# A change to a kernel

A Trainium2 kernel in Tile for eight cores. Each change is traced through the code before it is run; then its result is given, and at the end why.

## The inputs

From the reference program:

~~~python
kernel_name = 'mk_pixart_resid_d1_seqx_r4_155dff'
~~~

The reference program's inputs, by name, type and shape, before any split over the cores:

~~~text
x: bfloat16 [16, 256, 256]
ctx_1024: bfloat16 [16, 256, 256]
condB_tau: bfloat16 [16]
fside_BxS2_0: bfloat16 [16, 256]
L0_xcond_Wq: bfloat16 [256, 256]
L0_xcond_bq: bfloat16 [256]
L0_xcond_Wk: bfloat16 [256, 256]
L0_xcond_bk: bfloat16 [256]
L0_xcond_Wv: bfloat16 [256, 256]
L0_xcond_bv: bfloat16 [256]
L0_xcond_Wo: bfloat16 [256, 256]
L0_xcond_bo: bfloat16 [256]
L0_ffn_proj_w: bfloat16 [8, 256]
L0_ffn_proj_b: bfloat16 [8]
L0_ffn_expert_bias: bfloat16 [8]
L0_ffn_fc1_w: bfloat16 [8, 512, 256]
L0_ffn_fc1_b: bfloat16 [8, 512]
L0_ffn_fc2_w: bfloat16 [8, 256, 512]
L0_ffn_fc2_b: bfloat16 [8, 256]
L0_ffn_sh1_w: bfloat16 [1024, 256]
L0_ffn_sh1_b: bfloat16 [1024]
L0_ffn_sh2_w: bfloat16 [256, 1024]
L0_ffn_sh2_b: bfloat16 [256]
~~~

## The kernel

This version passes the check below. Lines that stand in the diff are not repeated here, as marked.

~~~python
from concourse import mybir
import concourse.bass as bass
import concourse.tile as tile
from concourse.masks import make_identity
F32 = mybir.dt.float32
BF = mybir.dt.bfloat16
U32 = mybir.dt.uint32
AF = mybir.ActivationFunctionType
OP = mybir.AluOpType
AX = mybir.AxisListType
GROUPS = [list(range(8))]
ALL8 = ("core_a", "core_b", "hbm")
CAP = 1280
def input_shard_spec():
    return {
        "x": (ALL8, None, None),
        "ctx_1024": (ALL8, None, None),
        "condB_tau": (ALL8,),
        "fside_BxS2_0": (ALL8, None),
        "L0_ffn_fc1_w": (ALL8, None, None),
        "L0_ffn_fc2_w": (ALL8, None, None),
        "L0_ffn_sh1_w": (ALL8, None),
        "L0_ffn_sh2_w": (None, ALL8),
    }
def kernel(tc, ins, outs):
    nc = tc.nc
    out = outs[0]
    V, S, G, T = nc.vector, nc.scalar, nc.gpsimd, nc.tensor
    with (
        tc.tile_pool(name="const", bufs=1) as cp,
        tc.tile_pool(name="work", bufs=1) as wp,
        tc.tile_pool(name="rot", bufs=3) as rp,
        tc.tile_pool(name="small", bufs=4) as sp,
        tc.tile_pool(name="psb", bufs=2, space=bass.MemoryType.PSUM) as psb,
# ... lines 35 to 72 stand in the diff
        pb_b = bcast_load("pb_b", ins["L0_ffn_proj_b"][:], 8, nc.sync)
        eb_b = bcast_load("eb_b", ins["L0_ffn_expert_bias"][:], 8, nc.sync)
# ... lines 75 to 165 stand in the diff
            transpose_block(ps[:, k * 128:(k + 1) * 128], s1_nat[:, k * 128:(k + 1) * 128])
        for m in range(2):
            transpose_block(ps[:, 256 + m * 128:256 + (m + 1) * 128], s2_nat[:, m, :])
        V.tensor_copy(wmine[:, 0:512], ps[:])
        ps = pst.tile([128, 2, 512], BF, tag="tr")
        for m in range(4):
# ... lines 172 to 185 stand in the diff
            ic = cc.remote_dma_broadcast_einops(wf2[:], wmine[:, 1536:2560], remote_sem=cc.sems[2], repeat="R p f -> S p R f")
# ... lines 187 to 192 stand in the diff
            transpose_block(ps[:, k, :], pw_nat[:, k * 128:(k + 1) * 128])
# ... lines 194 to 249 stand in the diff
                T.matmul(psz[:, t, :], x2T[:, k, t * 128:(t + 1) * 128], pwT[:, k, :], start=(k == 0), stop=(k == 1))
        z = wp.tile([128, 4, 8], F32, name="z")
        V.tensor_tensor(out=z[:], in0=psz[:], in1=pb_b[:].unsqueeze(1).to_broadcast([128, 4, 8]), op=OP.add)
        th = wp.tile([128, 4, 8], F32, name="th")
        S.activation(th[:], z[:], AF.Tanh, scale=0.5)
        sg = wp.tile([128, 4, 8], F32, name="sg")
        V.scalar_tensor_tensor(out=sg[:], in0=th[:], scalar=0.5, in1=ebh[:].unsqueeze(1).to_broadcast([128, 4, 8]), op0=OP.mult, op1=OP.add)
        V.tensor_scalar(out=sg[:], in0=sg[:], scalar1=1e-12, scalar2=None, op0=OP.max)
        top = wp.tile([128, 4, 8], F32, name="top")
# ... lines 259 to 264 stand in the diff
        den = wp.tile([128, 4, 1], F32, name="den")
        V.tensor_tensor(out=den[:], in0=top[:, :, 0:1], in1=top[:, :, 1:2], op=OP.add)
# ... lines 267 to 293 stand in the diff
                V.tensor_reduce(out=cnt[:], in_=cmp_[:], axis=AX.X, op=OP.add)
            psc = pst.tile([128, 15], F32, tag="tr")
            T.matmul(psc[:], ones_f[:], cnt[:], start=True, stop=True)
            ge = sp.tile([128, 15], F32, tag="ge")
            nn = sp.tile([128, 1], F32, tag="nn")
            V.tensor_scalar(out=ge[:], in0=psc[:], scalar1=float(CAP), scalar2=0.0, op0=OP.is_ge, op1=OP.add, accum_out=nn[:])
            lo2 = sp.tile([128, 1], F32, tag="lo2")
            V.scalar_tensor_tensor(out=lo2[:], in0=nn[:], scalar=step, in1=lo[:], op0=OP.mult, op1=OP.add)
            lo = lo2
# ... lines 303 to 330 stand in the diff
                    m = 2 * m2 + i
                    for k in range(2):
                        T.matmul(ps[:, i, :], wf1[:, e, k * 512 + m * 128:k * 512 + (m + 1) * 128], x2T[:, k, :],
                                 start=(k == 0), stop=(k == 1))
# ... lines 335 to 364 stand in the diff
~~~

## The check

Each version is built for the chip and then run in the instruction-level simulator with its race detector on. The run must end, and the outputs must be finite and agree with the reference within bounds. A version can fail by a data race, a semaphore race, a deadlock, NaN or inf, wrong values, a read of memory that it has not written, or a refusal by the build. The simulator fills memory that was never written with NaN and refuses most reads of bytes that still belong to an earlier tile. Tile gives a tile its slot at its first write; tiles of one tag take their slots in the order in which the code first writes them, while other ready work may be reordered; a deadlock over slots is found when the kernel is built.

## Change 1, to the kernel above

~~~diff
--- before.py
+++ after.py
@@ -35,38 +35,57 @@
         tc.tile_pool(name="psa", bufs=2, space=bass.MemoryType.PSUM) as psa,
         tc.tile_pool(name="pst", bufs=2, space=bass.MemoryType.PSUM) as pst,
     ):
+        ident = cp.tile([128, 128], BF, name="ident")
+        make_identity(nc, ident[:])
+        wT = {}
+        for n in "kq":
+            wT[n] = wp.tile([128, 2, 16, 32], BF, name=f"w{n}T")
+            V.memset(wT[n][:].rearrange("p a b c -> p (a b c)").bitcast(F32), 0.0)
+        eps = cp.tile([128, 1], F32, name="eps")
+        V.memset(eps[:], 1e-5)
+        nhalf = cp.tile([128, 2], F32, name="nhalf")
+        V.memset(nhalf[:], -0.5)
+        warm = cp.tile([128, 1], F32, name="warm")
+        S.activation(warm[:], eps[:], AF.Ln, bias=eps[:])
         x_sb = wp.tile([128, 4, 256], BF, name="x_sb")
         c_sb = wp.tile([128, 4, 256], BF, name="c_sb")
-        nc.sync.dma_start(out=c_sb[:], in_=ins["ctx_1024"][:, :, :].rearrange("b (t p) d -> p (b t) d", p=128))
-        nc.scalar.dma_start(out=x_sb[:], in_=ins["x"][:, :, :].rearrange("b (t p) d -> p (b t) d", p=128))
-        w_nat = {}
-        for i, n in enumerate(["k", "v", "q", "o"]):
-            w_nat[n] = wp.tile([128, 2, 256], BF, name=f"w{n}_nat")
-            eng = nc.sync if i % 2 == 0 else nc.scalar
+        w_nat = {n: wp.tile([128, 2, 256], BF, name=f"w{n}_nat") for n in "kvqo"}
+        def load_w(n, eng):
             eng.dma_start(out=w_nat[n][:], in_=ins[f"L0_xcond_W{n}"][:, :].rearrange("(t p) d -> p t d", p=128))
+        def load_rows(dst, src, eng):
+            for b in range(2):
+                eng.dma_start(out=dst[:, 2 * b:2 * b + 2, :], in_=src[b, :, :].rearrange("(t p) d -> p t d", p=128))
+        xv, cv = ins["x"], ins["ctx_1024"]
+        nc.sync.dma_start(out=x_sb[:, 0:2, :], in_=xv[0, :, :].rearrange("(t p) d -> p t d", p=128))
+        nc.scalar.dma_start(out=c_sb[:, 0:2, :], in_=cv[0, :, :].rearrange("(t p) d -> p t d", p=128))
+        load_w("k", nc.sync)
+        load_w("q", nc.scalar)
+        load_w("v", nc.sync)
+        nc.scalar.dma_start(out=c_sb[:, 2:4, :], in_=cv[1, :, :].rearrange("(t p) d -> p t d", p=128))
+        nc.sync.dma_start(out=x_sb[:, 2:4, :], in_=xv[1, :, :].rearrange("(t p) d -> p t d", p=128))
         bias_nat = wp.tile([96, 128], BF, name="bias_nat")
-        G.memset(bias_nat[:], 0.0)
-        G.memset(bias_nat[:].rearrange("r (j d) -> r j d", d=32)[32:36, :, 16:17], 1.0)
+        V.memset(bias_nat[:].bitcast(F32), 0.0)
         bn4 = bias_nat[:].rearrange("r (j d) -> r j d", d=32)
         G.dma_start(out=bn4[0:4, :, 0:16], in_=ins["L0_xcond_bq"][:].rearrange("(g j d) -> g j d", j=4, d=16))
         G.dma_start(out=bn4[32:36, :, 0:16], in_=ins["L0_xcond_bk"][:].rearrange("(g j d) -> g j d", j=4, d=16))
         G.dma_start(out=bias_nat[4:8, :], in_=ins["fside_BxS2_0"][:, :].rearrange("b (t p) -> (b t) p", p=128))
-        G.dma_start(out=bias_nat[8:16, :], in_=ins["L0_ffn_sh1_b"][:].rearrange("(m p) -> m p", p=128))
-        G.dma_start(out=bias_nat[64:96, :], in_=ins["L0_ffn_fc1_b"][:, :].rearrange("e (m p) -> (e m) p", p=128))
         def bcast_load(name, src, n, eng, parts=128):
             t = wp.tile([parts, n], BF, name=name)
             eng.dma_start(out=t[:], in_=src.unsqueeze(0).to_broadcast([parts, n]))
             return t
-        tau_b = bcast_load("tau_b", ins["condB_tau"][:], 2, nc.sync)
+        tau_b = bcast_load("tau_b", ins["condB_tau"][:], 2, G)
         bv_b = bcast_load("bv_b", ins["L0_xcond_bv"][:], 256, nc.sync)
+        G.dma_start(out=bias_nat[8:16, :], in_=ins["L0_ffn_sh1_b"][:].rearrange("(m p) -> m p", p=128))
+        G.dma_start(out=bias_nat[64:96, :], in_=ins["L0_ffn_fc1_b"][:, :].rearrange("e (m p) -> (e m) p", p=128))
         f1_nat = wp.tile([128, 4, 256], BF, name="f1_nat")
         f2_nat = wp.tile([128, 2, 512], BF, name="f2_nat")
         s1_nat = wp.tile([128, 256], BF, name="s1_nat")
         s2_nat = wp.tile([128, 2, 128], BF, name="s2_nat")
+        nc.sync.dma_start(out=s1_nat[:], in_=ins["L0_ffn_sh1_w"][:, :])
+        nc.sync.dma_start(out=s2_nat[:], in_=ins["L0_ffn_sh2_w"][:, :].rearrange("(m p) c -> p m c", p=128))
         nc.sync.dma_start(out=f1_nat[:], in_=ins["L0_ffn_fc1_w"][0, :, :].rearrange("(m p) c -> p m c", p=128))
-        nc.sync.dma_start(out=s1_nat[:], in_=ins["L0_ffn_sh1_w"][:, :])
         nc.sync.dma_start(out=f2_nat[:], in_=ins["L0_ffn_fc2_w"][0, :, :].rearrange("(m p) c -> p m c", p=128))
-        nc.sync.dma_start(out=s2_nat[:], in_=ins["L0_ffn_sh2_w"][:, :].rearrange("(m p) c -> p m c", p=128))
+        load_w("o", nc.sync)
         bo_b = bcast_load("bo_b", ins["L0_xcond_bo"][:], 256, nc.sync)
         pw_nat = wp.tile([8, 256], BF, name="pw_nat")
         nc.sync.dma_start(out=pw_nat[:], in_=ins["L0_ffn_proj_w"][:, :])
@@ -75,91 +94,153 @@
         sb2_b = bcast_load("sb2_b", ins["L0_ffn_sh2_b"][:], 256, nc.sync)
         fb2 = wp.tile([8, 256], BF, name="fb2")
         nc.sync.dma_start(out=fb2[:], in_=ins["L0_ffn_fc2_b"][:, :])
-        ident = cp.tile([128, 128], BF, name="ident")
-        make_identity(nc, ident[:])
-        identf = cp.tile([128, 128], F32, name="identf")
-        V.tensor_copy(identf[:], ident[:])
-        ones_f = cp.tile([128, 128], BF, name="ones_f")
-        V.memset(ones_f[:], 1.0)
-        nhalf = cp.tile([128, 1], F32, name="nhalf")
-        G.memset(nhalf[:], -0.5)
-        iota8 = cp.tile([128, 8], F32, name="iota8")
-        G.iota(iota8[:], pattern=[[1, 8]], base=0, channel_multiplier=0, allow_small_or_imprecise_dtypes=True)
-        grid = cp.tile([128, 15], F32, name="grid")
-        G.iota(grid[:], pattern=[[1, 15]], base=1, channel_multiplier=0, allow_small_or_imprecise_dtypes=True)
-        def layernorm(src, dst):
-            st = sp.tile([128, 6], F32, tag="bnst")
-            mv = sp.tile([128, 2], F32, tag="bnmv")
-            rs = sp.tile([128, 1], F32, tag="bnrs")
-            V.bn_stats(st[:], src)
-            V.bn_aggr(mv[:], st[:])
-            G.tensor_scalar(out=rs[:], in0=mv[:, 1:2], scalar1=1e-5, scalar2=None, op0=OP.add)
-            G.tensor_tensor(out=rs[:], in0=rs[:], in1=nhalf[:], op=OP.pow)
-            V.tensor_scalar(out=dst, in0=src, scalar1=mv[:, 0:1], scalar2=rs[:], op0=OP.subtract, op1=OP.mult)
         def transpose_block(dst_psum, src):
             p = src.shape[0]
             T.transpose(dst_psum, src, ident[:p, :p])
-        wT = {}
-        for n in ["k", "v", "q", "o"]:
+        def stats(src, mv):
+            st = sp.tile([128, 6], F32, tag="bnst")
+            V.bn_stats(st[:], src)
+            V.bn_aggr(mv, st[:])
+        def prep_w(n):
             ps = pst.tile([128, 2, 2, 128], BF, tag="tr")
             for t in range(2):
                 for k in range(2):
                     transpose_block(ps[:, k, t, :], w_nat[n][:, t, k * 128:(k + 1) * 128])
             if n in "kq":
-                wt = wp.tile([128, 2, 16, 32], BF, name=f"w{n}T")
-                G.memset(wt[:], 0.0)
-                V.tensor_copy(wt[:, :, :, 0:16], ps[:].rearrange("p k t (h d) -> p k (t h) d", d=16))
+                V.tensor_copy(wT[n][:, :, :, 0:16], ps[:].rearrange("p k t (h d) -> p k (t h) d", d=16))
             else:
-                wt = wp.tile([128, 2, 256], BF, name=f"w{n}T")
-                V.tensor_copy(wt[:], ps[:].rearrange("p k t d -> p k (t d)"))
-            wT[n] = wt
-        psbias = pst.tile([128, 96], BF, tag="tr")
-        transpose_block(psbias[:], bias_nat[:])
-        bcol = cp.tile([128, 96], F32, name="bcol")
-        V.tensor_copy(bcol[:], psbias[:])
-        dcol = cp.tile([128, 4], F32, name="dcol")
-        V.tensor_scalar(out=dcol[:], in0=psbias[:, 4:8], scalar1=0.25, scalar2=None, op0=OP.mult)
-        tau4 = cp.tile([128, 2], F32, name="tau4")
-        V.tensor_scalar(out=tau4[:], in0=tau_b[:], scalar1=0.25, scalar2=None, op0=OP.mult)
+                wT[n] = wp.tile([128, 2, 256], BF, name=f"w{n}T")
+                V.tensor_copy(wT[n][:], ps[:].rearrange("p k t d -> p k (t d)"))
         cT = wp.tile([128, 2, 512], BF, name="cT")
-        ps = pst.tile([128, 2, 512], BF, tag="tr")
-        for t in range(4):
-            for k in range(2):
-                transpose_block(ps[:, k, t * 128:(t + 1) * 128], c_sb[:, t, k * 128:(k + 1) * 128])
-        S.copy(cT[:], ps[:])
+        xT = wp.tile([128, 2, 512], BF, name="xT")
         xn = wp.tile([128, 4, 256], BF, name="xn")
-        for t in range(4):
-            layernorm(x_sb[:, t, :], xn[:, t, :])
-        xT = wp.tile([128, 2, 512], BF, name="xT")
-        ps = pst.tile([128, 2, 512], BF, tag="tr")
-        for t in range(4):
-            for k in range(2):
-                transpose_block(ps[:, k, t * 128:(t + 1) * 128], xn[:, t, k * 128:(k + 1) * 128])
-        S.copy(xT[:], ps[:])
         qp = wp.tile([128, 4, 512], BF, name="qp")
         kp = wp.tile([128, 4, 512], BF, name="kp")
-        wk4 = wT["k"][:].rearrange("p k (g j) d -> p k g (j d)", j=4)
-        wq4 = wT["q"][:].rearrange("p k (g j) d -> p k g (j d)", j=4)
-        for g in range(4):
-            ps = psb.tile([128, 2, 512], F32, tag="big")
-            for k in range(2):
-                T.matmul(ps[:, 0, :], wk4[:, k, g, :], cT[:, k, :], start=(k == 0), stop=(k == 1))
-            for k in range(2):
-                T.matmul(ps[:, 1, :], wq4[:, k, g, :], xT[:, k, :], start=(k == 0), stop=(k == 1))
-            S.activation(kp[:, g, :], ps[:, 0, :], AF.Identity, bias=bcol[:, 32 + g:33 + g])
-            for b in range(2):
-                V.tensor_scalar(out=qp[:, g, b * 256:(b + 1) * 256], in0=ps[:, 1, b * 256:(b + 1) * 256],
-                                scalar1=bcol[:, g:g + 1], scalar2=tau4[:, b:b + 1], op0=OP.add, op1=OP.mult)
         va = wp.tile([128, 4, 16, 17], BF, name="va")
-        G.memset(va[:, :, :, 16:17], 1.0)
-        for t in range(4):
-            ps = pst.tile([128, 256], F32, tag="tr")
-            for k in range(2):
-                T.matmul(ps[:], cT[:, k, t * 128:(t + 1) * 128], wT["v"][:, k, :], start=(k == 0), stop=(k == 1))
-            V.tensor_tensor(out=va[:, t, :, 0:16], in0=ps[:].rearrange("p (h d) -> p h d", d=16),
-                            in1=bv_b[:].rearrange("p (h d) -> p h d", d=16), op=OP.add)
+        V.memset(va[:, :, :, 16:17], 1.0)
+        bcol = cp.tile([128, 96], F32, name="bcol")
+        dcol = cp.tile([128, 4], F32, name="dcol")
+        tau4 = cp.tile([128, 2], F32, name="tau4")
+        def transpose_rows(dst, src, b, eng):
+            ps = pst.tile([128, 2, 256], BF, tag="tr")
+            for i in range(2):
+                for k in range(2):
+                    transpose_block(ps[:, k, i * 128:(i + 1) * 128], src[:, 2 * b + i, k * 128:(k + 1) * 128])
+            (S.copy if eng == "s" else V.tensor_copy)(dst[:, :, b * 256:(b + 1) * 256], ps[:])
+        def ln1(b):
+            mv = sp.tile([128, 2, 2], F32, tag="mv1")
+            for i in range(2):
+                stats(x_sb[:, 2 * b + i, :], mv[:, i, :])
+            lg = sp.tile([128, 2], F32, tag="lg")
+            S.activation(lg[:], mv[:, :, 1], AF.Ln, bias=eps[:])
+            rs = sp.tile([128, 2], F32, tag="rs1")
+            S.activation(rs[:], lg[:], AF.Exp, scale=-0.5)
+            for i in range(2):
+                V.tensor_scalar(out=xn[:, 2 * b + i, :], in0=x_sb[:, 2 * b + i, :], scalar1=mv[:, i, 0:1], scalar2=rs[:, i:i + 1],
+                                op0=OP.subtract, op1=OP.mult)
+        def proj(b):
+            wk4 = wT["k"][:].rearrange("p k (g j) d -> p k g (j d)", j=4)
+            wq4 = wT["q"][:].rearrange("p k (g j) d -> p k g (j d)", j=4)
+            tk = slice(b * 256, (b + 1) * 256)
+            for g2 in range(2):
+                ps = psb.tile([128, 2, 2, 256], F32, tag="big")
+                for gi in range(2):
+                    g = 2 * g2 + gi
+                    for k in range(2):
+                        T.matmul(ps[:, 0, gi, :], wk4[:, k, g, :], cT[:, k, tk], start=(k == 0), stop=(k == 1))
+                for gi in range(2):
+                    g = 2 * g2 + gi
+                    for k in range(2):
+                        T.matmul(ps[:, 1, gi, :], wq4[:, k, g, :], xT[:, k, tk], start=(k == 0), stop=(k == 1))
+                for gi in range(2):
+                    g = 2 * g2 + gi
+                    S.activation(kp[:, g, tk], ps[:, 0, gi, :], AF.Identity, bias=bcol[:, 32 + g:33 + g])
+                    V.tensor_scalar(out=qp[:, g, tk], in0=ps[:, 1, gi, :],
+                                    scalar1=bcol[:, g:g + 1], scalar2=tau4[:, b:b + 1], op0=OP.add, op1=OP.mult)
+            for i in range(2):
+                t = 2 * b + i
+                ps = psa.tile([128, 256], F32, tag="av")
+                for k in range(2):
+                    T.matmul(ps[:], cT[:, k, t * 128:(t + 1) * 128], wT["v"][:, k, :], start=(k == 0), stop=(k == 1))
+                V.tensor_tensor(out=va[:, t, :, 0:16], in0=ps[:].rearrange("p (h d) -> p h d", d=16),
+                                in1=bv_b[:].rearrange("p (h d) -> p h d", d=16), op=OP.add)
+        def small_prep():
+            psbias = pst.tile([128, 96], BF, tag="tr")
+            transpose_block(psbias[:], bias_nat[:])
+            V.tensor_copy(bcol[:], psbias[:])
+            V.tensor_scalar(out=dcol[:], in0=bcol[:, 4:8], scalar1=0.25, scalar2=None, op0=OP.mult)
+            V.tensor_scalar(out=tau4[:], in0=tau_b[:], scalar1=0.25, scalar2=None, op0=OP.mult)
         xb = wp.tile([128, 4, 256], F32, name="xb")
-        G.tensor_tensor(out=xb[:], in0=x_sb[:], in1=bo_b[:].unsqueeze(1).to_broadcast([128, 4, 256]), op=OP.add)
+        x1 = wp.tile([128, 4, 256], F32, name="x1")
+        xn2 = wp.tile([128, 4, 256], BF, name="xn2")
+        x2T = wp.tile([128, 2, 512], BF, name="x2T")
+        av = {}
+        def attn_unit(b, jj, gg):
+            if (b, 0) not in av:
+                for qt in range(2):
+                    av[b, qt] = psa.tile([128, 16, 17], F32, tag="av", name=f"av{b}{qt}")
+            pT = []
+            for kt in range(2):
+                ps = psb.tile([128, 2, 512], F32, tag="big")
+                for gi in range(2):
+                    for ji in range(2):
+                        j, g = 2 * jj + ji, 2 * gg + gi
+                        T.matmul(ps[:, ji, gi * 256:(gi + 1) * 256],
+                                 kp[32 * j:32 * j + 32, g, b * 256 + kt * 128:b * 256 + (kt + 1) * 128],
+                                 qp[32 * j:32 * j + 32, g, b * 256:(b + 1) * 256], start=True, stop=True)
+                p = rp.tile([128, 2, 2, 256], BF, tag="pT", bufs=6)
+                S.activation(p[:].rearrange("p a b c -> p (a b c)"), ps[:].rearrange("p a b -> p (a b)"),
+                             AF.Exp, bias=dcol[:, b * 2 + kt:b * 2 + kt + 1])
+                pT.append(p)
+            for gi in range(2):
+                for ji in range(2):
+                    h = 4 * (2 * gg + gi) + 2 * jj + ji
+                    for qt in range(2):
+                        for kt in range(2):
+                            T.matmul(av[b, qt][:, h, :], pT[kt][:, ji, gi, qt * 128:(qt + 1) * 128],
+                                     va[:, b * 2 + kt, h, :], start=(kt == 0), stop=(kt == 1))
+        def attn_out(b):
+            oT = rp.tile([128, 2, 256], BF, tag="oT", bufs=2)
+            pso = pst.tile([128, 2, 256], BF, tag="tr")
+            for qt in range(2):
+                rc = sp.tile([128, 16], F32, tag="rc")
+                V.reciprocal(rc[:], av[b, qt][:, :, 16])
+                o = rp.tile([128, 16, 16], BF, tag="o", bufs=2)
+                V.tensor_tensor(out=o[:], in0=av[b, qt][:, :, 0:16], in1=rc[:].unsqueeze(2).to_broadcast([128, 16, 16]), op=OP.mult)
+                of = o[:].rearrange("p h d -> p (h d)")
+                for k in range(2):
+                    transpose_block(pso[:, k, qt * 128:(qt + 1) * 128], of[:, k * 128:(k + 1) * 128])
+                V.tensor_copy(oT[:, :, qt * 128:(qt + 1) * 128], pso[:, :, qt * 128:(qt + 1) * 128])
+            ps2 = pst.tile([128, 2, 256], BF, tag="tr")
+            for qt in range(2):
+                t = b * 2 + qt
+                ps = psa.tile([128, 256], F32, tag="av")
+                for k in range(2):
+                    T.matmul(ps[:], oT[:, k, qt * 128:(qt + 1) * 128], wT["o"][:, k, :], start=(k == 0), stop=(k == 1))
+                V.tensor_tensor(out=x1[:, t, :], in0=ps[:], in1=xb[:, t, :], op=OP.add)
+                mv = sp.tile([128, 2], F32, tag="mv2")
+                stats(x1[:, t, :], mv[:])
+                ve = sp.tile([128, 1], F32, tag="ve2")
+                V.tensor_scalar(out=ve[:], in0=mv[:, 1:2], scalar1=1e-5, scalar2=None, op0=OP.add)
+                rs = sp.tile([128, 1], F32, tag="rs2")
+                G.tensor_tensor(out=rs[:], in0=ve[:], in1=nhalf[:, 0:1], op=OP.pow)
+                V.tensor_scalar(out=xn2[:, t, :], in0=x1[:, t, :], scalar1=mv[:, 0:1], scalar2=rs[:], op0=OP.subtract, op1=OP.mult)
+                for k in range(2):
+                    transpose_block(ps2[:, k, qt * 128:(qt + 1) * 128], xn2[:, t, k * 128:(k + 1) * 128])
+                V.tensor_copy(x2T[:, :, t * 128:(t + 1) * 128], ps2[:, :, qt * 128:(qt + 1) * 128])
+        transpose_rows(cT, c_sb, 0, "s")
+        prep_w("k")
+        ln1(0)
+        prep_w("q")
+        transpose_rows(xT, xn, 0, "s")
+        small_prep()
+        prep_w("v")
+        proj(0)
+        attn_unit(0, 0, 0)
+        transpose_rows(cT, c_sb, 1, "v")
+        ln1(1)
+        transpose_rows(xT, xn, 1, "v")
+        attn_unit(0, 0, 1)
         wmine = wp.tile([128, 2560], BF, name="wmine")
         ps = pst.tile([128, 512], BF, tag="tr")
         for k in range(2):
@@ -172,14 +253,14 @@
             for k in range(2):
                 transpose_block(ps[:, k, m * 128:(m + 1) * 128], f1_nat[:, m, k * 128:(k + 1) * 128])
         V.tensor_copy(wmine[:, 512:1536], ps[:].rearrange("p k f -> p (k f)"))
+        wsh = wp.tile([128, 8, 512], BF, name="wsh")
+        wf1 = wp.tile([128, 8, 1024], BF, name="wf1")
+        wf2 = wp.tile([128, 8, 1024], BF, name="wf2")
         ps = pst.tile([128, 4, 256], BF, tag="tr")
         for m in range(4):
             for d in range(2):
                 transpose_block(ps[:, m, d * 128:(d + 1) * 128], f2_nat[:, d, m * 128:(m + 1) * 128])
         V.tensor_copy(wmine[:, 1536:2560], ps[:].rearrange("p k f -> p (k f)"))
-        wsh = wp.tile([128, 8, 512], BF, name="wsh")
-        wf1 = wp.tile([128, 8, 1024], BF, name="wf1")
-        wf2 = wp.tile([128, 8, 1024], BF, name="wf2")
         with tc.collective(replica_groups=GROUPS, shared_outs=[wsh[:], wf1[:], wf2[:]], sems=3) as cc:
             ia = cc.remote_dma_broadcast_einops(wsh[:], wmine[:, 0:512], remote_sem=cc.sems[0], repeat="R p f -> S p R f")
             ib = cc.remote_dma_broadcast_einops(wf1[:], wmine[:, 512:1536], remote_sem=cc.sems[1], repeat="R p f -> S p R f")
@@ -187,6 +268,10 @@
             cc.wait_inc(cc.sems[0], ia, acquire=[wsh[:]])
             cc.wait_inc(cc.sems[1], ib, acquire=[wf1[:]])
             cc.wait_inc(cc.sems[2], ic, acquire=[wf2[:]])
+        attn_unit(0, 1, 0)
+        proj(1)
+        attn_unit(0, 1, 1)
+        prep_w("o")
         pwT = cp.tile([128, 2, 8], BF, name="pwT")
         ps = pst.tile([128, 2, 8], BF, tag="tr")
         for k in range(2):
@@ -194,56 +279,43 @@
         V.tensor_copy(pwT[:], ps[:])
         ebh = cp.tile([128, 8], F32, name="ebh")
         V.tensor_scalar(out=ebh[:], in0=eb_b[:], scalar1=0.5, scalar2=None, op0=OP.add)
-        x1 = wp.tile([128, 4, 256], F32, name="x1")
-        xn2 = wp.tile([128, 4, 256], BF, name="xn2")
-        x2T = wp.tile([128, 2, 512], BF, name="x2T")
-        for b in range(2):
-            av = [psa.tile([128, 16, 17], F32, tag="av", name=f"av{b}{qt}") for qt in range(2)]
-            for jj in range(2):
-                for gg in range(2):
-                    pT = []
-                    for kt in range(2):
-                        ps = psb.tile([128, 2, 512], F32, tag="big")
-                        for gi in range(2):
-                            for ji in range(2):
-                                j, g = 2 * jj + ji, 2 * gg + gi
-                                T.matmul(ps[:, ji, gi * 256:(gi + 1) * 256],
-                                         kp[32 * j:32 * j + 32, g, b * 256 + kt * 128:b * 256 + (kt + 1) * 128],
-                                         qp[32 * j:32 * j + 32, g, b * 256:(b + 1) * 256], start=True, stop=True)
-                        p = rp.tile([128, 2, 2, 256], BF, tag="pT", bufs=6)
-                        S.activation(p[:].rearrange("p a b c -> p (a b c)"), ps[:].rearrange("p a b -> p (a b)"),
-                                     AF.Exp, bias=dcol[:, b * 2 + kt:b * 2 + kt + 1])
-                        pT.append(p)
-                    for gi in range(2):
-                        for ji in range(2):
-                            h = 4 * (2 * gg + gi) + 2 * jj + ji
-                            for qt in range(2):
-                                for kt in range(2):
-                                    T.matmul(av[qt][:, h, :], pT[kt][:, ji, gi, qt * 128:(qt + 1) * 128],
-                                             va[:, b * 2 + kt, h, :], start=(kt == 0), stop=(kt == 1))
-            oT = rp.tile([128, 2, 256], BF, tag="oT", bufs=2)
-            pso = pst.tile([128, 2, 256], BF, tag="tr")
-            for qt in range(2):
-                t = b * 2 + qt
-                rc = sp.tile([128, 16], F32, tag="rc")
-                V.reciprocal(rc[:], av[qt][:, :, 16])
-                o = rp.tile([128, 16, 16], BF, tag="o", bufs=2)
-                V.tensor_tensor(out=o[:], in0=av[qt][:, :, 0:16], in1=rc[:].unsqueeze(2).to_broadcast([128, 16, 16]), op=OP.mult)
-                of = o[:].rearrange("p h d -> p (h d)")
-                for k in range(2):
-                    transpose_block(pso[:, k, qt * 128:(qt + 1) * 128], of[:, k * 128:(k + 1) * 128])
-            V.tensor_copy(oT[:], pso[:])
-            ps2 = pst.tile([128, 2, 256], BF, tag="tr")
-            for qt in range(2):
-                t = b * 2 + qt
-                ps = psa.tile([128, 256], F32, tag="av")
-                for k in range(2):
-                    T.matmul(ps[:], oT[:, k, qt * 128:(qt + 1) * 128], wT["o"][:, k, :], start=(k == 0), stop=(k == 1))
-                V.tensor_tensor(out=x1[:, t, :], in0=ps[:], in1=xb[:, t, :], op=OP.add)
-                layernorm(x1[:, t, :], xn2[:, t, :])
-                for k in range(2):
-                    transpose_block(ps2[:, k, qt * 128:(qt + 1) * 128], xn2[:, t, k * 128:(k + 1) * 128])
-            V.tensor_copy(x2T[:, :, b * 256:(b + 1) * 256], ps2[:])
+        identf = cp.tile([128, 128], F32, name="identf")
+        G.tensor_copy(identf[:], ident[:])
+        ones_f = cp.tile([128, 128], BF, name="ones_f")
+        G.memset(ones_f[:], 1.0)
+        iota8 = cp.tile([128, 8], F32, name="iota8")
+        G.iota(iota8[:], pattern=[[1, 8]], base=0, channel_multiplier=0, allow_small_or_imprecise_dtypes=True)
+        grid = cp.tile([128, 15], F32, name="grid")
+        G.iota(grid[:], pattern=[[1, 15]], base=1, channel_multiplier=0, allow_small_or_imprecise_dtypes=True)
+        G.tensor_tensor(out=xb[:], in0=x_sb[:], in1=bo_b[:].unsqueeze(1).to_broadcast([128, 4, 256]), op=OP.add)
+        attn_unit(1, 0, 0)
+        attn_out(0)
+        attn_unit(1, 0, 1)
+        attn_unit(1, 1, 0)
+        attn_unit(1, 1, 1)
+        hs = wp.tile([128, 8, 512], BF, name="hs")
+        acc = wp.tile([128, 4, 256], F32, name="acc")
+        def shared1(b):
+            tk = slice(b * 256, (b + 1) * 256)
+            for m4 in range(2):
+                ps = psb.tile([128, 4, 256], F32, tag="big")
+                for i in range(4):
+                    m = 4 * m4 + i
+                    for k in range(2):
+                        T.matmul(ps[:, i, :], wsh[:, m, k * 128:(k + 1) * 128], x2T[:, k, tk], start=(k == 0), stop=(k == 1))
+                for i in range(4):
+                    m = 4 * m4 + i
+                    S.activation(hs[:, m, tk], ps[:, i, :], AF.Gelu, bias=bcol[:, 8 + m:9 + m])
+        def shared2(t):
+            G.tensor_tensor(out=x1[:, t, :], in0=x1[:, t, :], in1=sb2_b[:], op=OP.add)
+            ps = psa.tile([128, 256], F32, tag="av")
+            for m in range(8):
+                T.matmul(ps[:], hs[:, m, t * 128:(t + 1) * 128], wsh[:, m, 256:512], start=(m == 0), stop=(m == 7))
+            V.tensor_tensor(out=acc[:, t, :], in0=ps[:], in1=x1[:, t, :], op=OP.add)
+        shared1(0)
+        attn_out(1)
+        shared2(0)
+        shared2(1)
         psz = pst.tile([128, 4, 8], F32, tag="tr")
         for t in range(4):
             for k in range(2):
@@ -259,6 +331,7 @@
         idx = wp.tile([128, 4, 8], U32, name="idx")
         for t in range(4):
             V.max(out=top[:, t, :], in_=sg[:, t, :])
+        for t in range(4):
             V.max_index(out=idx[:, t, :], in_max=top[:, t, :], in_values=sg[:, t, :])
         idf = wp.tile([128, 4, 2], F32, name="idf")
         V.tensor_copy(idf[:], idx[:, :, 0:2])
@@ -267,27 +340,30 @@
         V.reciprocal(den[:], den[:])
         w2 = wp.tile([128, 4, 2], F32, name="w2")
         V.tensor_tensor(out=w2[:], in0=top[:, :, 0:2], in1=den[:].to_broadcast([128, 4, 2]), op=OP.mult)
-        oh = [wp.tile([128, 4, 8], F32, name=f"oh{i}") for i in range(2)]
-        for i in range(2):
-            V.tensor_tensor(out=oh[i][:], in0=iota8[:].unsqueeze(1).to_broadcast([128, 4, 8]),
-                            in1=idf[:, :, i:i + 1].to_broadcast([128, 4, 8]), op=OP.is_equal)
-            V.tensor_tensor(out=oh[i][:], in0=oh[i][:], in1=w2[:, :, i:i + 1].to_broadcast([128, 4, 8]), op=OP.mult)
-        wet = wp.tile([128, 8, 4], F32, name="wet")
-        V.tensor_tensor(out=wet[:], in0=oh[0][:].rearrange("p t e -> p e t"), in1=oh[1][:].rearrange("p t e -> p e t"), op=OP.add)
-        mine = wp.tile([128, 8, 4], F32, name="mine")
+        oh = wp.tile([128, 4, 8, 2], F32, name="oh")
+        V.tensor_tensor(out=oh[:], in0=iota8[:].unsqueeze(1).unsqueeze(3).to_broadcast([128, 4, 8, 2]),
+                        in1=idf[:].unsqueeze(2).to_broadcast([128, 4, 8, 2]), op=OP.is_equal)
+        V.tensor_tensor(out=oh[:], in0=oh[:], in1=w2[:].unsqueeze(2).to_broadcast([128, 4, 8, 2]), op=OP.mult)
+        wet = wp.tile([128, 4, 8], F32, name="wet")
+        V.tensor_tensor(out=wet[:], in0=oh[:, :, :, 0], in1=oh[:, :, :, 1], op=OP.add)
+        wtp = pst.tile([32, 128], F32, tag="tr")
+        T.transpose(wtp[:], wet[:].rearrange("p t e -> p e t"), identf[:])
+        wts = wp.tile([32, 128], F32, name="wts")
+        V.tensor_copy(wts[:], wtp[:])
+        mine = wp.tile([128, 32], F32, name="mine")
         thr = wp.tile([128, 8], F32, name="thr")
+        with tc.collective(replica_groups=GROUPS, shared_outs=[mine[:]], sems=1) as cc:
+            inc = cc.remote_dma_broadcast_einops(mine[:], wts[:], remote_sem=cc.sems[0], rearrange="R (S a) (b f) -> S (a b R) f", sizes=dict(a=4, b=4, f=32))
+            cc.wait_inc(cc.sems[0], inc, acquire=[mine[:]])
+        shared1(1)
         lo = wp.tile([128, 1], F32, name="lo")
-        with tc.collective(replica_groups=GROUPS, shared_outs=[mine[:]], sems=1) as cc:
-            inc = cc.remote_dma_broadcast_einops(mine[:], wet[:], remote_sem=cc.sems[0], rearrange="R p S f -> S p R f")
-            cc.wait_inc(cc.sems[0], inc, acquire=[mine[:]])
         V.memset(lo[:], 0.0)
-        mf = mine[:].rearrange("p r t -> p (r t)")
         for it in range(6):
             step = 16.0 ** -(it + 1)
             cand = sp.tile([128, 15], F32, tag="cand")
             V.tensor_scalar(out=cand[:], in0=grid[:], scalar1=step, scalar2=lo[:], op0=OP.mult, op1=OP.add)
             cmp_ = sp.tile([128, 15, 32], BF, tag="cmp")
-            V.tensor_tensor(out=cmp_[:], in0=mf.unsqueeze(1).to_broadcast([128, 15, 32]),
+            V.tensor_tensor(out=cmp_[:], in0=mine[:].unsqueeze(1).to_broadcast([128, 15, 32]),
                             in1=cand[:].unsqueeze(2).to_broadcast([128, 15, 32]), op=OP.is_ge)
             cnt = sp.tile([128, 15], BF, tag="cnt")
             with nc.allow_low_precision("counts up to 32 are exact"):
@@ -303,28 +379,8 @@
         with tc.collective(replica_groups=GROUPS, shared_outs=[thr[:]], sems=1) as cc:
             inc = cc.remote_dma_broadcast_einops(thr[:].unsqueeze(2), lo[:], remote_sem=cc.sems[0], repeat="R p f -> S p R f")
             cc.wait_inc(cc.sems[0], inc, acquire=[thr[:]])
-        kept = wp.tile([128, 8, 4], F32, name="kept")
-        V.tensor_tensor(out=kept[:], in0=wet[:], in1=thr[:].unsqueeze(2).to_broadcast([128, 8, 4]), op=OP.is_ge)
-        V.tensor_tensor(out=kept[:], in0=kept[:], in1=wet[:], op=OP.mult)
-        hs = wp.tile([128, 8, 512], BF, name="hs")
-        for m2 in range(4):
-            ps = psb.tile([128, 2, 512], F32, tag="big")
-            for i in range(2):
-                m = 2 * m2 + i
-                for k in range(2):
-                    T.matmul(ps[:, i, :], wsh[:, m, k * 128:(k + 1) * 128], x2T[:, k, :], start=(k == 0), stop=(k == 1))
-            for i in range(2):
-                m = 2 * m2 + i
-                S.activation(hs[:, m, :], ps[:, i, :], AF.Gelu, bias=bcol[:, 8 + m:9 + m])
-        acc = wp.tile([128, 4, 256], F32, name="acc")
-        V.tensor_tensor(out=x1[:], in0=x1[:], in1=sb2_b[:].unsqueeze(1).to_broadcast([128, 4, 256]), op=OP.add)
-        for t in range(4):
-            ps = psa.tile([128, 256], F32, tag="av")
-            for m in range(8):
-                T.matmul(ps[:], hs[:, m, t * 128:(t + 1) * 128], wsh[:, m, 256:512], start=(m == 0), stop=(m == 7))
-            V.tensor_tensor(out=acc[:, t, :], in0=ps[:], in1=x1[:, t, :], op=OP.add)
         he = [wp.tile([128, 4, 512], BF, name=f"he{e}") for e in range(8)]
-        for e in range(8):
+        def expert1(e):
             for m2 in range(2):
                 ps = psb.tile([128, 2, 512], F32, tag="big")
                 for i in range(2):
@@ -335,30 +391,36 @@
                 for i in range(2):
                     m = 2 * m2 + i
                     S.activation(he[e][:, m, :], ps[:, i, :], AF.Gelu, bias=bcol[:, 64 + e * 4 + m:65 + e * 4 + m])
+        shared2(2)
+        shared2(3)
+        for e in range(8):
+            expert1(e)
+        ktok = wp.tile([128, 4, 8], F32, name="ktok")
+        V.tensor_tensor(out=ktok[:], in0=wet[:], in1=thr[:].unsqueeze(1).to_broadcast([128, 4, 8]), op=OP.is_ge)
+        V.tensor_tensor(out=ktok[:], in0=ktok[:], in1=wet[:], op=OP.mult)
         wkT = wp.tile([8, 4, 128], BF, name="wkT")
         psw = pst.tile([8, 4, 128], F32, tag="tr")
-        ktok = wp.tile([128, 4, 8], F32, name="ktok")
-        V.tensor_copy(ktok[:], kept[:].rearrange("p e t -> p t e"))
         for t in range(4):
             T.transpose(psw[:, t, :], ktok[:, t, :], identf[:])
         V.tensor_copy(wkT[:], psw[:])
         ob = wp.tile([128, 4, 256], BF, name="ob")
-        every = wp.tile([128, 8, 4, 256], BF, name="every")
+        every = [wp.tile([128, 8, 256], BF, name=f"every{t}") for t in range(4)]
+        ov = out[:, :, :].rearrange("(r b) (h p) d -> p r (b h) d", b=2, p=128)
         for t in range(4):
             ps = psa.tile([128, 256], F32, tag="av")
             T.matmul(ps[:], wkT[:, t, :], fb2[:], start=True, stop=True)
             V.tensor_tensor(out=acc[:, t, :], in0=ps[:], in1=acc[:, t, :], op=OP.add)
-            for e in range(8):
-                ps = psa.tile([128, 256], F32, tag="av")
-                for m in range(4):
-                    T.matmul(ps[:], he[e][:, m, t * 128:(t + 1) * 128], wf2[:, e, m * 256:(m + 1) * 256], start=(m == 0), stop=(m == 3))
-                dst = acc[:, t, :] if e < 7 else ob[:, t, :]
-                V.scalar_tensor_tensor(out=dst, in0=ps[:], scalar=ktok[:, t, e:e + 1], in1=acc[:, t, :], op0=OP.mult, op1=OP.add)
-        ov = out[:, :, :].rearrange("(r b) (h p) d -> p r (b h) d", b=2, p=128)
-        for hf in range(2):
-            with tc.collective(replica_groups=GROUPS, shared_outs=[every[:]], sems=1) as cc:
-                inc = cc.remote_dma_broadcast_einops(every[:, :, 2 * hf:2 * hf + 2, :], ob[:, 2 * hf:2 * hf + 2, :], remote_sem=cc.sems[0], repeat="R p t f -> S p R t f")
-                cc.wait_inc(cc.sems[0], inc, acquire=[every[:]])
-            for b in range(2):
-                t = 2 * hf + b
-                (nc.sync if b == 0 else nc.scalar).dma_start(out=ov[:, :, t, :], in_=every[:, :, t, :])
+            for e2 in range(4):
+                ps = (psa if e2 % 2 else pst).tile([128, 2, 256], F32, tag="av" if e2 % 2 else "tr")
+                for i in range(2):
+                    e = 2 * e2 + i
+                    for m in range(4):
+                        T.matmul(ps[:, i, :], he[e][:, m, t * 128:(t + 1) * 128], wf2[:, e, m * 256:(m + 1) * 256], start=(m == 0), stop=(m == 3))
+                for i in range(2):
+                    e = 2 * e2 + i
+                    dst = acc[:, t, :] if e < 7 else ob[:, t, :]
+                    V.scalar_tensor_tensor(out=dst, in0=ps[:, i, :], scalar=ktok[:, t, e:e + 1], in1=acc[:, t, :], op0=OP.mult, op1=OP.add)
+            with tc.collective(replica_groups=GROUPS, shared_outs=[every[t][:]], sems=1) as cc:
+                inc = cc.remote_dma_broadcast_einops(every[t][:], ob[:, t, :], remote_sem=cc.sems[0], repeat="R p f -> S p R f")
+                cc.wait_inc(cc.sems[0], inc, acquire=[every[t][:]])
+            nc.sync.dma_start(out=ov[:, :, t, :], in_=every[t][:])
~~~

### Trace

1. Hunks in order.
 - Constants: `ident`, `eps`, `nhalf` [128,2], `warm`, and `wT["k"]`/`wT["q"]` zeroed through an F32 bitcast. Row loads are split by batch; the 1.0 memset of `bias_nat` is gone.
 - Helpers: `prep_w`, `transpose_rows`, `ln1` (Ln/Exp), `proj(b)`, `attn_unit`, `attn_out`. Tags "tr", "big", "av", "pT", "o", "rc".
 - Order: attention units, projections and the weight broadcast are interleaved. `shared1`/`shared2` are split by batch.
 - Routing: `oh` [128,4,8,2], `wet` [128,4,8], an F32 transpose to `wts` [32,128], and `mine` [128,32] through a new rearrange.
 - Tail: `expert1`, `ktok` direct from `wet`, `every` as four tiles, four output collectives, and the expert accumulators alternate between `psa` and `pst`.

2. Does losing the 1.0 in `bias_nat` change the scores? It sat in the K bias at d=16. On the Q side, d=16 has zero weights and zero bias, so `qp` is (0+0)*tau = 0 there and the product was 0 either way. The whole tile is still written: `V.memset(bias_nat[:].bitcast(F32), 0.0)` covers 96 x 64 words, before the DMAs into rows 0:4, 32:36, 4:8, 8:16 and 64:96.

3. Are `wT["k"]`/`wT["q"]` whole? The memset covers 1024 bf16 as 512 words, and `prep_w` then fills `[:, :, :, 0:16]`. `wT["v"]` comes from `prep_w("v")` before `proj(0)`, and `wT["o"]` from `prep_w("o")` before `attn_out(0)`. `bcol`, `dcol`, `tau4` come from `small_prep()` before `proj(0)`. `load_rows` is never called.

4. `ln1`: `mv[:, i, :]` gets mean and variance, `mv[:, :, 1]` goes to Ln with bias `eps`, and Exp with scale -0.5 gives (var+1e-5)^-0.5. That matches the removed pow. The Trainium skill, on ScalarE activation tables, places exp and ln in one shared set and gives exp an error far below bf16 resolution. `attn_out` keeps the pow on GpSimd with SBUF operands.

5. PSUM space: "big" is 4 KiB x 2 = 4 banks, "av" at most [128,2,256] F32 = 2 KiB x 2, "tr" at most 2 KiB x 2. That makes 8 banks, which fits.

6. Do two groups in one bank harm each other? In `proj`, `ps[:, 0, 0, :]` runs k=0,1 and ends before `ps[:, 0, 1, :]` starts. The Trainium skill's PSUM page says a starting matmul clears bits, not data, so the finished first group keeps its sums. `shared1` (two per bank) and the expert pairs (i=0 over m=0..3, then i=1) are the same. In `proj`, ScalarE reads bank 0 and VectorE bank 1. The score matmuls of row tiles ji=0 and ji=1 go to `ps[:, ji, ...]`, separate banks.

7. Slots of "av", 2 buffers, in first-write order: v0, v1 (`proj(0)`); av00, av01; v2, v3 (`proj(1)`); av10, av11; two `ps` of `attn_out(0)`; two of `attn_out(1)`; then `shared2`. `proj(1)` stands before `attn_unit(0, 1, 1)`, which still writes av00 and av01. Is that a cycle?
 v2 needs av00 or av01 released, hence `attn_out(0)`'s reciprocal and multiply, hence `attn_unit(0, 1, 1)`. That unit reads kp and qp columns 0:256 and va blocks t=0,1, all from `proj(0)` but for the ones column of `va`, which `V.memset(va[:, :, :, 16:17], 1.0)` writes earlier. `proj(1)` writes columns 256:512 and blocks t=2,3, so no bytes overlap.
 Its "big" tiles follow the two of `proj(1)`, which are released by the kp/qp evacuations and need no "av" slot. The "pT" tiles number 6 through `attn_unit(0, 1, 0)`, and the next reuse a slot after its AV matmuls. So the unit can be scheduled ahead of v2's matmuls, and the chain ends.

8. Second suspicion: `attn_out(0)`'s `ps` follows av10 and av11, which live until `attn_out(1)`, written later. Releasing av10/av11 needs units (1,0,0)..(1,1,1) and the `V.reciprocal` and multiply of `attn_out(1)`.
 The units need va t=2,3 (v2, v3, freed by their own evacuation), and "big" tiles that all precede those of `shared1(0)`. The multiply needs an "o" slot: o of batch 0 is freed by its transposes into `pso`, which need only "tr" slots after `prep_w("o")` and `pwT`. "rc" has 4 buffers.
 The later `pso` of batch 1 does come after `ps2` of batch 0, but av10/av11 are released by VectorE reads before any write to that `pso`. So `ps` of `attn_out(0)` gets its slot, then x1, `ps2`, `x2T`, `shared1(0)`. No cycle; it rests on ready VectorE work being hoisted over blocked work.

9. Could a collective sit within one of these chains? Both lie between the weight collective and the `mine` collective, so holding across either is not involved.

10. Inside `attn_out`, `pso` is written for qt=0, read by VectorE, then written for qt=1 in the same bank. One tile orders accesses to its bank between two engines, so there is no collision. `ps2` and `x2T` follow the same form.

11. `oh`: three free dims 4, 8, 2. in0 steps are 0,1,0 and in1 steps 2,0,1. The Trainium skill describes tensor_tensor as three 3-D patterns, with the partition taken apart, so the patterns fit. The index pair is distinct per token, and `oh[..., 0] + oh[..., 1]` gives the weight per expert.

12. `T.transpose(wtp[:], wet[:].rearrange("p t e -> p e t"), identf[:])`: 8 x 4 columns, steps 1 and 8, give 32 rows ordered e*4+t. Output and input are both F32. `identf` is written by GpSimd earlier. The builder's view of a 3-D input to a transpose is not shown.

13. The exchange `"R (S a) (b f) -> S (a b R) f"`, a=4, b=4, f=32: row S*4+t of sender R, columns b*32.., lands at partition t*32+b*8+R of core S. Tokens: 4 x 4 x 8 = 128 partitions, 32 each, all 4096 exactly once. First: t=0,b=0,R=0 at partition 0; middle: 2,1,3 at 75; last: 3,3,7 at 127. The count is a sum over all partitions and columns, so the permutation is harmless. The Trainium skill's DMA page warns of SBUF patterns stepping partitions in a later dim; here a and b merge to 16 partitions of step 8, yet how the helper lowers the pattern is not printed.

14. Threshold: `lo` counts expert S on core S, and `thr` column R is core R's threshold. `thr[:].unsqueeze(1)` broadcasts over t and matches `wet`'s e axis. `ktok` equals the old transposed `kept`.

15. Tail: `every[t]` is 8 x 256 x 2 = 4 KiB, four of them, as before. Each is its own shared output, received before its store; `ov[:, :, t, :]` is [128,8,256], the same shape. `acc[:, t, :]` is written by `shared2(t)` for t=0..3 before use; `ob` is written at e=7. `x1[:, t, :]` gains `sb2_b` on GpSimd from SBUF, after the statistics read it.

16. Forecast. No certain fault was met. The largest risk is the interleaved "av" order, closed by `V.tensor_tensor(out=o[:], in0=av[b, qt][:, :, 0:16], ...)`, which frees av10/av11 without any blocked PSUM slot. The riskiest new access is the remote write to `mine`, received by `cc.wait_inc(cc.sems[0], inc, acquire=[mine[:]])`. A slot deadlock at build, then a refusal of the new rearrange or 3-D transpose, are the remaining ways to fail. A pass is expected.

Verdict before the run: it passes the check (chance of passing: 73 in 100).

### Result

The version was refused by the build.

~~~text
AssertionError: matmul: the stationary operand (lhsT) lowers to [[32, 128], [1, 8], [8, 4]], which must be a [K, M] pattern with exactly one free dimension (got 3 dims including the partition dim); slice or rearrange lhsT so its free dims merge (the compiler back end: "RHS AP can only have one free dimension")
~~~

## Trying a fix

Step 12 found the access and left open how the builder treats it. In the message, `[32, 128]` is 128 partitions of 32 elements, `[1, 8]` is the e axis and `[8, 4]` the t axis of `wet[:].rearrange("p t e -> p e t")`. Steps 1 and 8 cannot merge, so `wet` must be stored e-major.

~~~diff
--- before.py
+++ after.py
@@ -345,8 +345,9 @@
                         in1=idf[:].unsqueeze(2).to_broadcast([128, 4, 8, 2]), op=OP.is_equal)
         V.tensor_tensor(out=oh[:], in0=oh[:], in1=w2[:].unsqueeze(2).to_broadcast([128, 4, 8, 2]), op=OP.mult)
-        wet = wp.tile([128, 4, 8], F32, name="wet")
-        V.tensor_tensor(out=wet[:], in0=oh[:, :, :, 0], in1=oh[:, :, :, 1], op=OP.add)
+        wet = wp.tile([128, 8, 4], F32, name="wet")
+        wte = wet[:].rearrange("p e t -> p t e")
+        V.tensor_tensor(out=wte, in0=oh[:, :, :, 0], in1=oh[:, :, :, 1], op=OP.add)
         wtp = pst.tile([32, 128], F32, tag="tr")
-        T.transpose(wtp[:], wet[:].rearrange("p t e -> p e t"), identf[:])
+        T.transpose(wtp[:], wet[:].rearrange("p e t -> p (e t)"), identf[:])
         wts = wp.tile([32, 128], F32, name="wts")
         V.tensor_copy(wts[:], wtp[:])
@@ -397,6 +398,6 @@
             expert1(e)
         ktok = wp.tile([128, 4, 8], F32, name="ktok")
-        V.tensor_tensor(out=ktok[:], in0=wet[:], in1=thr[:].unsqueeze(1).to_broadcast([128, 4, 8]), op=OP.is_ge)
-        V.tensor_tensor(out=ktok[:], in0=ktok[:], in1=wet[:], op=OP.mult)
+        V.tensor_tensor(out=ktok[:], in0=wte, in1=thr[:].unsqueeze(1).to_broadcast([128, 4, 8]), op=OP.is_ge)
+        V.tensor_tensor(out=ktok[:], in0=ktok[:], in1=wte, op=OP.mult)
         wkT = wp.tile([8, 4, 128], BF, name="wkT")
         psw = pst.tile([8, 4, 128], F32, tag="tr")
~~~

The stationary operand becomes one run of 32 elements, and the transposed rows keep the order e*4+t that the exchange expects. VectorE writes and reads `wte` with steps 1 and 4, as logical [128, 4, 8], so values and tile size stay the same. The refusal came before the exchange to `mine` and the slot order of "av" were proven. Those two may hide a second fault; a pass is more likely than not. Chance of passing: 66 in 100.

The patched version passed the check.

The run confirms that the merged operand builds and that the exchange to `mine` and the "av" order pass; it did not run on a chip. The patch cures the fault and keeps all of the change, with no added instruction. "must be stored e-major" is too strong: `"p t e -> p (t e)"` would merge as well, with rows t*8+e, if the exchange read `(a S)`. That form was not run.

## Why change 1 failed

Outside the DoubleRow modes, the free dims of a TensorE stationary operand must merge into exactly one; two of them, each of more than one element, merge only if the outer step equals the inner step times the inner count. The rule comes from the message, and the TensorE page of the Trainium skill makes a transpose a matmul with the data as one operand. Before the change `wet` was sent and read by VectorE for `kept`, never transposed; `ktok[:, t, :]` was.

On a chip. The build refuses this version, so no program exists and nothing reaches a chip.

The trace in hindsight. Step 12 computed the deciding fact, "8 x 4 columns, steps 1 and 8", then checked only row order, dtype and the earlier write of `identf`, and left the operand's legality open. Step 16 listed "a refusal of the new rearrange or 3-D transpose" as a remaining way to fail while forecasting a pass. The printed code gave a hint: the data operand of the other transposes is a whole two-dimensional tile or a plain column slice, or is first merged, as in `of = o[:].rearrange("p h d -> p (h d)")`.

Step 11 leaned on patterns fitting three dims for VectorE; that budget does not carry over to a TensorE stationary operand. Step 9 is false as stated: `attn_unit(0, 0, 0)` first writes av00 and av01 before the weight collective, and `attn_out(0)` releases them after it, so those slots are held across it. That does no harm here, because `cc.wait_inc` by default holds no engine and the later uses of av00 and av01 touch none of `wsh`, `wf1` and `wf2`.

The order arguments over "av" slots in steps 7 and 8 are borne out only in that the patched version, which keeps those lines, passed.

To carry over. When a change gives TensorE, outside the DoubleRow modes, a rearranged view as its stationary operand, be it the `lhsT` of a matmul or the data of a transpose, work out the steps and counts of its free dims and check that they merge into one: outer step equal to inner step times inner count.
